# Deeper software pipeline for the attention phase: projections run two batches ahead, and the second layernorm and routing run two batches behind

A Trainium2 kernel in raw Bass, reviewed for correctness before it was run.

## The reference

~~~python
import numpy as np
import jax
import jax.numpy as jnp
def _softmax(x, axis=-1):
    return jax.nn.softmax(x, axis=axis)
def _gelu(x):
    return jax.nn.gelu(x, approximate=True)
def _silu(x):
    return jax.nn.silu(x)
def _sigmoid(x):
    return jax.nn.sigmoid(x)
def _layernorm(x, axis=-1, eps=1e-05):
    m = jnp.mean(x, axis=axis, keepdims=True)
    v = jnp.var(x, axis=axis, keepdims=True)
    return (x - m) / jnp.sqrt(v + eps)
def _scatter_add(tgt, idx, src, axis=0):
    return tgt.at[idx].add(src)
def _segment_sum(src, seg, n):
    return jax.ops.segment_sum(src, seg, n)
kernel_name = 'mk_xattn_ffn_d1_seqx_r4_1bffce'
def setup_inputs(seed: int=0):
    np.random.seed(seed)
    _w = jnp.asarray
    def _rec_inputs():
        import jax
        import jax.numpy as jnp
        _rk = jax.random.key(seed)
        x = -0.0002928 + 1 * jax.random.normal(jax.random.fold_in(_rk, 1), (16, 128, 256), jnp.float32)
        _lenS = 128 - jax.random.randint(jax.random.fold_in(_rk, 7), (16,), 0, max(1, 128 // 4) + 1, jnp.int32)
        _lenS2 = 128 - jax.random.randint(jax.random.fold_in(_rk, 8), (16,), 0, max(1, 128 // 4) + 1, jnp.int32)
        _ctx_1024P = jax.random.normal(jax.random.fold_in(_rk, 11), (16, 16, 256), jnp.float32)
        _ctx_1024c = jax.random.dirichlet(jax.random.fold_in(_rk, 511), 0.3 * jnp.ones((16,), jnp.float32), (16, 128))
        _ctx_1024t = jnp.einsum('bsk,bkd->bsd', _ctx_1024c, _ctx_1024P)
        _ctx_1024t = _ctx_1024t * jax.lax.rsqrt(jnp.mean(jnp.square(_ctx_1024t)) + 1e-12) * 0.953939
        ctx_1024 = -1.39393e-06 + 0.999914 * (_ctx_1024t + 0.3 * jax.random.normal(jax.random.fold_in(_rk, 611), (16, 128, 256), jnp.float32))
        return (x, ctx_1024)
    x, ctx_1024 = _rec_inputs()
    def _L0_xattn_setup():
        import jax, jax.numpy as jnp
        import numpy as np
        HIDDEN = 256
        HEADS = 16
        HEAD_DIM = HIDDEN // HEADS
        key = jax.random.key(seed)
        ks = jax.random.split(key, 11)
        B, S = (2, 512)
        s = 1.0 / np.sqrt(HIDDEN)
        return {'query': jax.random.normal(ks[0], (B, S, HIDDEN), jnp.float32), 'key': jax.random.normal(ks[1], (B, S, HIDDEN), jnp.float32), 'value': jax.random.normal(ks[2], (B, S, HIDDEN), jnp.float32), 'Wq': jax.random.normal(ks[3], (HIDDEN, HIDDEN), jnp.float32) * s, 'bq': jnp.zeros((HIDDEN,), jnp.float32), 'Wk': jax.random.normal(ks[4], (HIDDEN, HIDDEN), jnp.float32) * s, 'bk': jnp.zeros((HIDDEN,), jnp.float32), 'Wv': jax.random.normal(ks[5], (HIDDEN, HIDDEN), jnp.float32) * s, 'bv': jnp.zeros((HIDDEN,), jnp.float32), 'Wo': jax.random.normal(ks[6], (HIDDEN, HIDDEN), jnp.float32) * s, 'bo': jnp.zeros((HIDDEN,), jnp.float32)}
    _L0_xattn_all = _L0_xattn_setup()
    _L0_xattn_in = {k: v for k, v in _L0_xattn_all.items() if k in ('Wq', 'bq', 'Wk', 'bk', 'Wv', 'bv', 'Wo', 'bo')}
    del _L0_xattn_all
    def _L0_ffn_setup():
        import jax, jax.numpy as jnp
        import numpy as np
        B, S, H, F, E = (4, 512, 256, 1024, 8)
        key = jax.random.key(seed)
        ks = jax.random.split(key, 8)
        s = 1.0 / np.sqrt(H)
        sf = 1.0 / np.sqrt(F)
        return {'x': jax.random.normal(ks[0], (B, S, H), jnp.float32), 'wr': jax.random.uniform(ks[1], (H, E), jnp.float32, -s, s), 'br': jax.random.uniform(ks[2], (E,), jnp.float32, -s, s), 'w1': jax.random.uniform(ks[3], (E, H, F), jnp.float32, -s, s), 'b1': jax.random.uniform(ks[4], (E, F), jnp.float32, -s, s), 'w2': jax.random.uniform(ks[5], (E, F, H), jnp.float32, -sf, sf), 'b2': jax.random.uniform(ks[6], (E, H), jnp.float32, -sf, sf)}
    _L0_ffn_all = _L0_ffn_setup()
    _L0_ffn_in = {k: v for k, v in _L0_ffn_all.items() if k in ('wr', 'br', 'w1', 'b1', 'w2', 'b2')}
    del _L0_ffn_all
    return {'x': x, 'ctx_1024': ctx_1024, 'L0_xattn_Wq': _L0_xattn_in['Wq'], 'L0_xattn_bq': _L0_xattn_in['bq'], 'L0_xattn_Wk': _L0_xattn_in['Wk'], 'L0_xattn_bk': _L0_xattn_in['bk'], 'L0_xattn_Wv': _L0_xattn_in['Wv'], 'L0_xattn_bv': _L0_xattn_in['bv'], 'L0_xattn_Wo': _L0_xattn_in['Wo'], 'L0_xattn_bo': _L0_xattn_in['bo'], 'L0_ffn_wr': _L0_ffn_in['wr'], 'L0_ffn_br': _L0_ffn_in['br'], 'L0_ffn_w1': _L0_ffn_in['w1'], 'L0_ffn_b1': _L0_ffn_in['b1'], 'L0_ffn_w2': _L0_ffn_in['w2'], 'L0_ffn_b2': _L0_ffn_in['b2']}
def reference(x, ctx_1024, L0_xattn_Wq, L0_xattn_bq, L0_xattn_Wk, L0_xattn_bk, L0_xattn_Wv, L0_xattn_bv, L0_xattn_Wo, L0_xattn_bo, L0_ffn_wr, L0_ffn_br, L0_ffn_w1, L0_ffn_b1, L0_ffn_w2, L0_ffn_b2):
    import jax
    import jax.numpy as jnp
    def _L0_xattn_ref(query, key, value, Wq, bq, Wk, bk, Wv, bv, Wo, bo):
        import jax, jax.numpy as jnp
        import numpy as np
        HIDDEN = 256
        HEADS = 16
        HEAD_DIM = HIDDEN // HEADS
        B, S, _ = query.shape
        Q = query @ Wq.T + bq
        K = key @ Wk.T + bk
        V = value @ Wv.T + bv
        Q = Q.reshape(B, S, HEADS, HEAD_DIM).transpose(0, 2, 1, 3)
        K = K.reshape(B, S, HEADS, HEAD_DIM).transpose(0, 2, 1, 3)
        V = V.reshape(B, S, HEADS, HEAD_DIM).transpose(0, 2, 1, 3)
        scale = jnp.sqrt(jnp.float32(HEAD_DIM))
        energy = jnp.einsum('bhqd,bhkd->bhqk', Q, K) / scale
        attn = jax.nn.softmax(energy, axis=-1)
        x = jnp.einsum('bhqk,bhkd->bhqd', attn, V)
        x = x.transpose(0, 2, 1, 3).reshape(B, S, HIDDEN)
        return x @ Wo.T + bo
    def _L0_ffn_ref(x, wr, br, w1, b1, w2, b2):
        import jax, jax.numpy as jnp
        import numpy as np
        B, S, H, F, E = (4, 512, 256, 1024, 8)
        scores = jnp.einsum('bsh,he->bse', x, wr) + br
        expert_id = jnp.argmax(scores, axis=-1)
        h = jnp.einsum('bsh,ehf->ebsf', x, w1) + b1[:, None, None, :]
        h = jax.nn.gelu(h, approximate=False)
        y = jnp.einsum('ebsf,efh->ebsh', h, w2) + b2[:, None, None, :]
        one_hot = jax.nn.one_hot(expert_id, E, dtype=x.dtype)
        out = jnp.einsum('ebsh,bse->bsh', y, one_hot)
        return out
    x = x + _L0_xattn_ref(_layernorm(x, axis=-1), ctx_1024, ctx_1024, L0_xattn_Wq, L0_xattn_bq, L0_xattn_Wk, L0_xattn_bk, L0_xattn_Wv, L0_xattn_bv, L0_xattn_Wo, L0_xattn_bo)
    x = x + _L0_ffn_ref(_layernorm(x, axis=-1), L0_ffn_wr, L0_ffn_br, L0_ffn_w1, L0_ffn_b1, L0_ffn_w2, L0_ffn_b2)
    return x
_drawn_inputs = setup_inputs
def setup_inputs(seed=0):
    import zlib
    import numpy as np
    out = dict(_drawn_inputs(seed))
    spreads = {'L0_xattn_bq': (0.0, 0.1),
     'L0_xattn_bk': (0.0, 0.8),
     'L0_xattn_bv': (0.0, 0.1),
     'L0_xattn_bo': (0.0, 0.1)}
    factors = {'L0_ffn_b1': 5.143, 'L0_ffn_b2': 3.612}
    for name, (base, spread) in spreads.items():
        noise = np.random.default_rng([zlib.crc32(name.encode()), seed]).standard_normal(out[name].shape)
        drawn = base * np.exp(spread * noise) if base else spread * noise
        out[name] = jnp.asarray(drawn.astype(out[name].dtype))
    for name, factor in factors.items():
        out[name] = (out[name] * factor).astype(out[name].dtype)
    return out
~~~

## The kernel before

This version passed the check below.

Parts that the change does not touch are left out, as marked.

~~~python
from contextlib import ExitStack
import concourse.bass as bass
from concourse import mybir
ALU = mybir.AluOpType
ACT = mybir.ActivationFunctionType
AX_X = mybir.AxisListType.X
F32 = mybir.dt.float32
F16 = mybir.dt.float16
BF16 = mybir.dt.bfloat16
I32 = mybir.dt.int32
class Batch:
    def __init__(self, half, parity):
        self.half, self.p, self.n = half, parity, half * 2 + parity
def cross_attention_moe_kernel(nc, x, ctxT, wqT, bqT, wkT, bkT, wvT, bv, woT, bo, wr, br, w1, b1T, w2, b2, out):
    NB, S, D = x.shape
    P = 128
    KC = D // P
    HEADS = 16
    HD = D // HEADS
    HG = P // HD
    QUAD = 4
    NQ = HEADS // QUAD
    E, _, F = w1.shape
    FC = F // P
    NTOK = NB * S
    TILES = NTOK // P
    SLOTS = (NTOK + E * (P - 1)) // P
    SLOTS_W = SLOTS + SLOTS % 2
    EPS = 1e-5
    SCALE = float(HD) ** -0.5
    NEWTON_STEPS = 3
    NEWTON_OPS = 3 + 3 * NEWTON_STEPS
    RSQRT_MAGIC = 0x5F3759DF
    OUT_OF_BOUNDS = 2 * NTOK
    PARTS = 3
    PRODUCTS = PARTS * (PARTS + 1) // 2
    SR = PRODUCTS * HD
    SCAN = (NB - 1).bit_length()
    assert S == P and D == KC * P and E * TILES == P
    with ExitStack() as ctx:
        def sb(name, shape, dt=F32):
            return ctx.enter_context(nc.sbuf_tensor(name, shape, dt))
        def psum(name, shape, dt=F32):
            return ctx.enter_context(nc.psum_tensor(name, shape, dt))
        def sem(name):
            return ctx.enter_context(nc.semaphore(name))
# ... lines 47 to 112 left out
        PAD = E
# ... lines 114 to 138 left out
        y_sb = record[:, 0].rearrange("p (b d) -> p b d", b=2)
        x1_b2 = record[:, 1].rearrange("p (b d) -> p b d", b=2)
        b2_sb = stacks[:].rearrange("p o h c s -> p (o h c s)").bitcast(F32)[:, 0:E * D]
        banks = [psum(f"bank{i}", [P, 512]) for i in range(8)]
        S_BANK, O_BANK, T_BANK = banks[0:3], banks[3], banks[4:6]
        Y_BANK = banks[2:4]
        BANK_A, BANK_B = banks[6], banks[7]
        records = nc.dram_tensor("records", [NTOK, 2 * D], F32).ap()
        q_turn, k_turn = (nc.dram_tensor(n, [PARTS * HD, HG * KC * P], BF16).ap() for n in ("q_turn", "k_turn"))
        names = """consts_pool consts_dve wq_in wk_in wv_in wo_in wr_in bias_in w1_in w2_in b2_in
            xb_done k_split q_split k_parted q_parted k_turned q_turned k_stacked q_stacked k_ready v_ready v_taken xT_ready xT_taken q_ready q_taken
            stats1 aggr1 stats2 aggr2 newton xn_done xn2_done scores_ready max_done neg_done exp_done
            probsT_ready probsT_taken values_weighed recip_done recip_d_done rT_ready rT_taken oT_done
            y_ready x1_done x2T_ready x2T_taken logits_ready logits_taken
            onehot_done rank_ready seen_done code_done hot_done total_ready table ids_T_ready ids_T_done
            ids_ready ids_taken index_done slots_done
            idx_copied scattered xeT_ready xeT_taken h_ready h_taken hT_ready gelu_done ye_ready ye_done
            b2_done""".split()
        sm = {n: sem(n) for n in names}
        x_in = [sem("x_in0"), sem("x_in1")]
        ctx_in = [sem("ctx_in0"), sem("ctx_in1")]
        record_out = [sem("record_out0"), sem("record_out1")]
        gathered_in = [sem("gathered_in0"), sem("gathered_in1")]
        y_out = [sem("y_out0"), sem("y_out1")]
        STACKED = 16 * PARTS
        EARLY = range(NQ - 1)
        def held(eng, value):
            return value if isinstance(value, int) else eng.to_reg(value)
        def steps(eng, first, step, last):
            first()
            step(Batch(0, 0), Batch(0, 1), Batch(1, 0), None)
            step(Batch(0, 1), Batch(1, 0), Batch(1, 1), Batch(0, 0))
            step(Batch(1, 0), Batch(1, 1), Batch(2, 0), Batch(0, 1))
            with eng.Fori(1, NB // 2 - 2) as j:
                step(Batch(j, 1), Batch(j + 1, 0), Batch(j + 1, 1), Batch(j, 0))
                step(Batch(j + 1, 0), Batch(j + 1, 1), Batch(j + 2, 0), Batch(j, 1))
            h = NB // 2 - 1
            step(Batch(h - 1, 1), Batch(h, 0), Batch(h, 1), Batch(h - 1, 0))
            step(Batch(h, 0), Batch(h, 1), None, Batch(h - 1, 1))
            step(Batch(h, 1), None, None, Batch(h, 0))
            last(Batch(h, 1))
        def slots(eng, body):
            assert SLOTS % 2 == 1
            body(0, 0, 0)
            with eng.Fori(0, SLOTS // 2) as j:
                body(j * 2 + 1, 1, j)
                body(j * 2 + 2, 0, j + 1)
        block = ctx.enter_context(nc.Block())
        @block.sync
        def _(sp):
            def load(b):
                sp.dma_start(ctx_sb[:, b.p], ctxT[bass.ds(b.n, 1)].rearrange("o (c p) s -> p (o c) s", p=P)).then_inc(ctx_in[b.p], 16)
                sp.dma_start(x_sb[:, b.p], x[bass.ds(b.n, 1)].rearrange("o p d -> p (o d)")).then_inc(x_in[b.p], 16)
            def turn_parts(b, parts, turned, split, parted, turn, stacked):
                out = turned.rearrange("(t d) (h f) -> t h d f", t=PARTS, h=HG)
                for i in range(PARTS):
                    if i == 0:
                        first_part, before_it = held(sp, b.n + 1), held(sp, b.n * STACKED)
                        sp.wait_ge(sm[split], first_part)
                        if not (isinstance(b.n, int) and b.n == 0):
                            sp.wait_ge(sm[stacked], before_it)
                    else:
                        sp.wait_ge(sm[parted], b.n * PARTS + (i + 1))
                    sp.dma_start(out[i], parts[:, i]).then_inc(sm[turn], 16)
            def stack(b, dst, turned, turn, stacked, is_q):
                done, scored = held(sp, (b.n + 1) * STACKED), held(sp, b.n * NQ)
                sp.wait_ge(sm[turn], done)
                if not (isinstance(b.n, int) and b.n == 0):
                    sp.wait_ge(sm["scores_ready"], scored)
                row = 0
                for i in range(PARTS):
                    n = (PARTS - i) * HD
                    if is_q:
                        src = turned.rearrange("(t d) f -> t d f", t=PARTS)[i:i + 1].broadcast_to([PARTS - i, HD, HG * KC * P])
                    else:
                        src = turned[0:n]
                    sp.dma_start(dst[row:row + n].rearrange("p h c s -> p (h c s)"), src).then_inc(sm[stacked], 16)
                    row += n
            def make_stacks(b):
                turn_parts(b, q_parts, q_turn, "q_split", "q_parted", "q_turned", "q_stacked")
                turn_parts(b, k_parts, k_turn, "k_split", "k_parted", "k_turned", "k_stacked")
                stack(b, q_stack, q_turn, "q_turned", "q_stacked", True)
                stack(b, k_stack, k_turn, "k_turned", "k_stacked", False)
            def save_record(b):
                sp.wait_ge(sm["xn2_done"], b.n + 1)
                sp.dma_start(records[bass.ds(b.n * P, P), :], record[:, b.p]).then_inc(record_out[b.p], 16)
            def first():
                for b, names in ((Batch(0, 0), (("wk_in", wk_sb, wkT), ("wv_in", wv_sb, wvT), ("wq_in", wq_sb, wqT))),
                                 (Batch(0, 1), (("wo_in", wo_sb, woT),))):
                    load(b)
                    for name, dst, src in names:
                        sp.dma_start(dst[:], src.rearrange("(c p) n -> p c n", p=P)).then_inc(sm[name], 16)
                sp.dma_start(wr_sb[:], wr.rearrange("(c p) e -> p c e", p=P)).then_inc(sm["wr_in"], 16)
                make_stacks(Batch(0, 0))
            def step(b, nxt, after, prev):
                if after is not None:
                    sp.wait_ge(sm["v_ready"], b.n + 1)
                    sp.wait_ge(sm["xn_done"], b.n + 1)
                    sp.wait_ge(sm["xb_done"], b.n + 1)
                    load(after)
                if nxt is not None:
                    make_stacks(nxt)
                if prev is not None:
                    save_record(prev)
            def last(b):
                save_record(b)
                sp.dma_start(b2_sb, b2.rearrange("(o n) -> o n", o=1).broadcast_to([P, E * D])).then_inc(sm["b2_in"], 16)
            steps(sp, first, step, last)
        @block.gpsimd
        def _(pool):
            g = nc.gpsimd
            g.memset(v_diag[:], 0.0)
            g.memset(ident[:], 0.0)
            g.memset(before[:], 1.0)
            g.memset(ends[:], 0.0)
            g.memset(seen[:], 0.0).then_inc(sm["consts_pool"], 1)
            pool.wait_ge(sm["consts_pool"], 1)
            g.affine_select(out=ident[:], in_=ident[:], compare_op=ALU.not_equal, fill=1.0, base=0,
                            pattern=[[-1, P]], channel_multiplier=1)
            g.affine_select(out=before[:], in_=before[:], compare_op=ALU.is_ge, fill=0.0, base=-1,
                            pattern=[[1, P]], channel_multiplier=-1)
            g.memset(ones[:], 1.0)
# ... lines 261 to 263 left out
            g.iota(rev_i[:], pattern=[[-1, E]], base=E, channel_multiplier=0)
            g.iota(tok_i[:], pattern=[[P, NB]], base=1, channel_multiplier=1)
            g.iota(slot_i[:], pattern=[[1, SLOTS_W]], base=0, channel_multiplier=0).then_inc(sm["consts_pool"], 1)
            pool.wait_ge(sm["consts_pool"], 2)
            g.tensor_copy(iota_row[:], iota_i[:])
            g.tensor_copy(iota_part[:], iota_part_i[:])
# ... lines 270 to 272 left out
            def add_bo(b, used):
                pool.wait_ge(x_in[b.p], (b.half + 1) * 16)
                if used is not None:
                    pool.wait_ge(sm["x1_done"], used.n + 1)
                g.tensor_tensor(xb_sb[:, b.p], x_sb[:, b.p], bo_sb[:], ALU.add).then_inc(sm["xb_done"], 1)
            def split(b, whole, parts, split, parted):
                flat = whole[:].rearrange("p c s -> p (c s)")
                pool.wait_ge(sm[split], b.n + 1)
                g.tensor_tensor(flat, flat, parts[:, 0], ALU.subtract).then_inc(sm[parted], 1)
                pool.wait_ge(sm[parted], b.n * PARTS + 1)
                g.tensor_tensor(parts[:, 1], flat, zero[:].broadcast_to([P, KC * P]), ALU.add)\
                    .then_inc(sm[parted], 1)
                pool.wait_ge(sm[parted], b.n * PARTS + 2)
                g.tensor_tensor(parts[:, 2], flat, parts[:, 1], ALU.subtract).then_inc(sm[parted], 1)
            def first():
                b = Batch(0, 0)
                pool.wait_ge(sm["bias_in"], 16 * 6)
                split(b, kT, k_parts, "k_split", "k_parted")
                split(b, qT, q_parts, "q_split", "q_parted")
                add_bo(b, None)
            def step(b, nxt, after, prev):
                if nxt is not None:
                    split(nxt, qT, q_parts, "q_split", "q_parted")
                    split(nxt, kT, k_parts, "k_split", "k_parted")
                    add_bo(nxt, prev)
            steps(pool, first, step, lambda b: None)
            def scatter(s, p, j):
                if not (isinstance(j, int) and j == 0):
                    pool.wait_ge(y_out[p], j * 16)
                g.tensor_copy(s_idx[:, p], scatter_i[:, bass.ds(s, 1)]).then_inc(sm["scattered"], 1)
                count = held(pool, s + 1)
                pool.wait_ge(sm["index_done"], 2)
                pool.wait_ge(sm["scattered"], count)
                pool.wait_ge(sm["ye_done"], count)
                g.indirect_dma_start(out=out[:, :], out_offset=bass.IndirectOffsetOnAxis(ap=s_idx[:, p], axis=0),
                                     in_=y_sb[:, p], in_offset=None, bounds_check=NTOK - 1, oob_is_err=False)\
                    .then_inc(y_out[p], 16)
            def gather(s, p, wait_used=True):
                if wait_used:
                    pool.wait_ge(sm["b2_done"], s - 1)
                    pool.wait_ge(sm["xeT_taken"], s - 1)
                g.tensor_copy(g_idx[:, p], gather_i[:, bass.ds(s, 1)]).then_inc(sm["idx_copied"], 1)
                copied = held(pool, s + 1)
                pool.wait_ge(sm["index_done"], 2)
                pool.wait_ge(sm["idx_copied"], copied)
                g.indirect_dma_start(out=gathered[:, p], out_offset=None, in_=records[:, :],
                                     in_offset=bass.IndirectOffsetOnAxis(ap=g_idx[:, p], axis=0))\
                    .then_inc(gathered_in[p], 16)
            pool.wait_ge(sm["index_done"], 2)
            for p in range(2):
                pool.wait_ge(record_out[p], 16 * (NB // 2))
            gather(0, 0, False)
            gather(1, 1, False)
# ... lines 326 to 335 left out
            for s in range(done, SLOTS):
                if s + 2 < SLOTS:
                    gather(s + 2, s % 2)
                scatter(s, s % 2, s // 2)
            pool.wait_ge(y_out[0], 16 * ((SLOTS + 1) // 2))
            pool.wait_ge(y_out[1], 16 * (SLOTS // 2))
        @block.scalar
        def _(act):
# ... lines 344 to 352 left out
            def load_expert(b):
# ... lines 354 to 357 left out
                else:
                    act.dma_start(w2_sb[:, e].rearrange("p o c d -> p (o c) d"),
                                  w2[e].rearrange("o (c p) d -> p (o c) d", p=P)).then_inc(sm["w2_in"], 16)
            def exps(b, q):
                act.wait_ge(sm["neg_done"], b.n * NQ + (q + 1))
                for i in range(QUAD):
                    h = QUAD * q + i
# ... lines 365 to 367 left out
            def take_split(b, ready, turned, split, bank, bias, whole, parts):
# ... lines 369 to 376 left out
                ins.then_inc(sm[split], 1)
            def take_k(b):
                take_split(b, "k_ready", "k_turned", "k_split", BANK_B, bk_sb, kT, k_parts)
            def take_q(b):
                take_split(b, "q_ready", "q_turned", "q_split", BANK_A, bq_sb, qT, q_parts)
            def take_xT(b):
                act.wait_ge(sm["xT_ready"], b.n + 1)
                a.copy(xnT[:], BANK_A[:, 0:D].rearrange("p (c s) -> p c s", c=KC)).then_inc(sm["xT_taken"], 1)
            def take_x2T(b):
                act.wait_ge(sm["x2T_ready"], b.n + 1)
                a.copy(x2T[:], BANK_B[:, 0:D].rearrange("p (c s) -> p c s", c=KC)).then_inc(sm["x2T_taken"], 1)
            def take_probsT(b, q):
                act.wait_ge(sm["probsT_ready"], b.n * NQ + (q + 1))
                if q >= 2:
                    act.wait_ge(sm["values_weighed"], b.n * NQ + (q - 1))
                elif not (isinstance(b.n, int) and b.n == 0):
                    act.wait_ge(sm["values_weighed"], b.n * NQ + (q - 1))
                a.copy(probsT[:, q % 2], T_BANK[q % 2][:]).then_inc(sm["probsT_taken"], 1)
            def take_rT(b):
                act.wait_ge(sm["rT_ready"], b.n + 1)
                a.copy(recipsT[:], O_BANK[:, D:2 * D].rearrange("p (c s) -> p c s", c=KC)).then_inc(sm["rT_taken"], 1)
            def first():
                act.wait_ge(sm["bias_in"], 16 * 6)
                b = Batch(0, 0)
                take_k(b)
                take_xT(b)
                take_q(b)
                for q in EARLY:
                    exps(b, q)
            def step(b, nxt, after, prev):
                load_expert(b)
                if nxt is not None:
                    take_xT(nxt)
                exps(b, NQ - 1)
                if nxt is not None:
                    take_q(nxt)
                take_probsT(b, 0)
                if nxt is not None:
                    take_k(nxt)
                for q in range(1, NQ):
                    take_probsT(b, q)
                if nxt is not None:
                    exps(nxt, 0)
                if prev is not None:
                    take_x2T(prev)
                take_rT(b)
                if nxt is not None:
                    exps(nxt, 1)
                    exps(nxt, 2)
            def last(b):
                take_x2T(b)
            steps(act, first, step, last)
            with nc.scalar.register("slot_expert_act") as reg:
                def expert_gelu(s, p, j):
                    a.reg_load(reg, slot_e_i[0:1, bass.ds(s, 1)])
                    e = nc.s_assert_within(a.snap(reg), 0, E - 1)
                    for c in range(FC):
                        if c % 4 == 0:
                            act.wait_ge(sm["hT_ready"], s * 2 + (c // 4 + 1))
                        ins = a.activation(hT[:, c], T_BANK[c // 4][:, P * (c % 4):P * (c % 4 + 1)], ACT.Gelu,
                                           bias=b1_sb[:, bass.ds(e * FC + c, 1)])
                        if c % 4 == 3:
                            ins.then_inc(sm["gelu_done"], 1)
                act.wait_ge(sm["slots_done"], 1)
                slots(act, expert_gelu)
        @block.vector
        def _(dve):
            v = nc.vector
            LN2, LN1 = 0, 1
            def stats_of(src, col, name, count):
                count = held(dve, count)
# ... lines 448 to 451 left out
            def stats_x(b):
# ... lines 453 to 455 left out
                stats_of(x_sb[:, b.p], LN1, "1", b.n + 1)
            def inverse_roots(turn):
                n = [0]
                def link(ins):
# ... lines 460 to 465 left out
                for _ in range(NEWTON_STEPS):
# ... lines 467 to 469 left out
                    link(v.scalar_tensor_tensor(out=nw_y[:], in0=nw_u[:], scalar=1.5, in1=nw_y[:],
                                                op0=ALU.add, op1=ALU.mult))
            def normalize(dst, src, col, done):
                v.tensor_scalar(dst, src, mean_var[:, col, 0:1], nw_y[:, col:col + 1],
                                ALU.subtract, ALU.mult).then_inc(done, 1)
            def maxima(b, q):
                dve.wait_ge(sm["scores_ready"], b.n * NQ + (q + 1))
                hs = slice(QUAD * q, QUAD * (q + 1))
                v.tensor_reduce(row_max[:, hs], S_BANK[q % 3][:].rearrange("p (h k) -> p h k", k=P), AX_X,
                                ALU.max).then_inc(sm["max_done"], 1)
                dve.wait_ge(sm["max_done"], b.n * NQ + (q + 1))
                v.tensor_scalar(neg_max[:, hs], row_max[:, hs], -SCALE, None, ALU.mult).then_inc(sm["neg_done"], 1)
            def residual(b):
                dve.wait_ge(sm["y_ready"], b.n + 1)
                dve.wait_ge(sm["xb_done"], b.n + 1)
                if not isinstance(b.n, int) or b.n >= 2:
                    dve.wait_ge(record_out[b.p], b.half * 16)
                v.tensor_tensor(record[:, b.p, 0:D], BANK_A[:, 0:D], xb_sb[:, b.p], ALU.add)\
                    .then_inc(sm["x1_done"], 1)
                dve.wait_ge(sm["x1_done"], b.n + 1)
                stats_of(record[:, b.p, 0:D], LN2, "2", b.n + 1)
            def take_v(b):
                dve.wait_ge(sm["v_ready"], b.n + 1)
                for c in range(KC):
                    blocks = v_diag[:, b.p, c].rearrange("p h (i d) -> p (h i) d", d=HD)[:, ::HG + 1, :]
                    ins = v.tensor_tensor(blocks, BANK_B[:, P * c:P * (c + 1)].rearrange("p (h d) -> p h d", d=HD),
                                          bv_sb[:, P * c:P * (c + 1)].rearrange("p (h d) -> p h d", d=HD), ALU.add)
                ins.then_inc(sm["v_taken"], 1)
            def take_logits(b):
                dve.wait_ge(sm["logits_ready"], b.n + 1)
                v.tensor_tensor(logits[:, bass.ds(b.n, 1)].rearrange("p o e -> p (o e)"), BANK_A[:, 0:E], br_sb[:],
                                ALU.add).then_inc(sm["logits_taken"], 1)
            def reciprocals(b):
                dve.wait_ge(sm["exp_done"], (b.n + 1) * NQ)
                v.reciprocal(recips[:], sums[:, b.p]).then_inc(sm["recip_done"], 1)
                dve.wait_ge(sm["recip_done"], b.n + 1)
                v.tensor_copy(recips_d[:], recips[:].unsqueeze(2).broadcast_to([P, HEADS, HD]))\
                    .then_inc(sm["recip_d_done"], 1)
            def normalize_heads(b):
                dve.wait_ge(sm["rT_taken"], b.n + 1)
                dve.wait_ge(sm["values_weighed"], (b.n + 1) * NQ)
                v.tensor_tensor(oT[:, b.p], O_BANK[:, 0:D].rearrange("p (c s) -> p c s", c=KC), recipsT[:],
                                ALU.mult).then_inc(sm["oT_done"], 1)
            def first():
                v.memset(mean_var[:], 1.0).then_inc(sm["consts_dve"], 1)
                dve.wait_ge(sm["consts_dve"], 1)
                dve.wait_ge(sm["consts_pool"], 3)
                dve.wait_ge(sm["bias_in"], 16 * 6)
                b = Batch(0, 0)
                stats_x(b)
                dve.wait_ge(sm["aggr1"], 1)
                inverse_roots(0)
                normalize(xn[:], x_sb[:, 0], LN1, sm["xn_done"])
                take_v(b)
                stats_x(Batch(0, 1))
                dve.wait_ge(sm["aggr1"], 2)
                inverse_roots(1)
                dve.wait_ge(sm["xT_ready"], 1)
                normalize(xn[:], x_sb[:, 1], LN1, sm["xn_done"])
                for q in EARLY:
                    maxima(b, q)
            def step(b, nxt, after, prev):
                maxima(b, NQ - 1)
                if prev is not None:
                    residual(prev)
                if after is not None:
                    stats_x(after)
                    dve.wait_ge(sm["aggr1"], after.n + 1)
                if prev is not None:
                    dve.wait_ge(sm["aggr2"], prev.n + 1)
                inverse_roots(b.n + 2)
                if after is not None:
                    dve.wait_ge(sm["xT_ready"], b.n + 2)
                    normalize(xn[:], x_sb[:, after.p], LN1, sm["xn_done"])
                if nxt is not None:
                    take_v(nxt)
                if prev is not None:
                    normalize(record[:, prev.p, D:2 * D], record[:, prev.p, 0:D], LN2, sm["xn2_done"])
                reciprocals(b)
                if nxt is not None:
                    for q in EARLY:
                        maxima(nxt, q)
                normalize_heads(b)
                if prev is not None:
                    take_logits(prev)
            def last(b):
                residual(b)
                dve.wait_ge(sm["aggr2"], b.n + 1)
                inverse_roots(b.n + 3)
                normalize(record[:, b.p, D:2 * D], record[:, b.p, 0:D], LN2, sm["xn2_done"])
                take_logits(b)
            steps(dve, first, step, last)
            n = [0]
            def link(ins):
                n[0] += 1
                ins.then_inc(sm["table"], 1)
                dve.wait_ge(sm["table"], n[0])
            by_expert, by_place = [P, NB, E], [P, NB, P]
            dve.wait_ge(sm["logits_taken"], NB)
            link(v.tensor_reduce(best[:], logits[:], AX_X, ALU.max))
            link(v.tensor_tensor(keyed[:], logits[:], best[:].unsqueeze(2).broadcast_to(by_expert), ALU.is_equal))
            link(v.tensor_tensor(keyed[:], keyed[:], rev[:].unsqueeze(1).broadcast_to(by_expert), ALU.mult))
            link(v.tensor_reduce(key[:], keyed[:], AX_X, ALU.max))
            v.tensor_tensor(onehot[:], keyed[:], key[:].unsqueeze(2).broadcast_to(by_expert), ALU.is_equal)\
                .then_inc(sm["onehot_done"], 1)
            dve.wait_ge(sm["onehot_done"], 1)
            link(v.tensor_copy(seen[:, 0, 1:], onehot[:]))
            for k in range(SCAN):
                d = 1 << k
                link(v.tensor_tensor(seen[:, (k + 1) % 2, 1 + d:], seen[:, k % 2, 1 + d:],
                                     seen[:, k % 2, 1:NB + 1 - d], ALU.add))
                if k == SCAN - 1:
                    v.tensor_copy(seen[:, (k + 1) % 2, 1:1 + d], seen[:, k % 2, 1:1 + d]).then_inc(sm["seen_done"], 1)
                else:
                    link(v.tensor_copy(seen[:, (k + 1) % 2, 1:1 + d], seen[:, k % 2, 1:1 + d]))
            link(v.tensor_scalar(e_code[:], key[:], -float(TILES), float(E * TILES), ALU.mult, ALU.add))
# ... lines 586 to 670 left out
        def _(pe):
            t = nc.tensor
            def project_k(b):
                pe.wait_ge(ctx_in[b.p], (b.half + 1) * 16)
                for m in range(KC):
# ... lines 676 to 678 left out
                ins.then_inc(sm["k_ready"], 1)
            def project_v(b):
                for c in range(KC):
                    ins = t.matmul(BANK_B[:, 0:D], ctx_sb[:, b.p, c], wv_sb[:, c], start=(c == 0), stop=(c == KC - 1))
                ins.then_inc(sm["v_ready"], 1)
            def turn_x(b):
                pe.wait_ge(sm["xn_done"], b.n + 1)
                for c in range(KC):
                    ins = t.transpose(BANK_A[:, P * c:P * (c + 1)], xn[:, P * c:P * (c + 1)], ident[:])
                ins.then_inc(sm["xT_ready"], 1)
            def project_q(b):
                pe.wait_ge(sm["xT_taken"], b.n + 1)
                for m in range(KC):
# ... lines 692 to 694 left out
                ins.then_inc(sm["q_ready"], 1)
            def scores(b, qs):
                if qs[0] == 0:
                    pe.wait_ge(sm["q_stacked"], (b.n + 1) * STACKED)
                    pe.wait_ge(sm["k_stacked"], (b.n + 1) * STACKED)
                for q in qs:
                    if q == NQ - 1:
                        pe.wait_ge(sm["exp_done"], b.n * NQ + 1)
                    elif q == 0 and not (isinstance(b.n, int) and b.n == 0):
                        pe.wait_ge(sm["exp_done"], b.n * NQ)
                    for i in range(QUAD):
                        c, h = divmod(q * QUAD + i, HG)
                        ins = t.matmul(S_BANK[q % 3][:, P * i:P * (i + 1)], q_stack[0:SR, h, c], k_stack[0:SR, h, c],
                                       start=True, stop=True)
                    ins.then_inc(sm["scores_ready"], 1)
            def project_o(b):
                pe.wait_ge(sm["oT_done"], b.n + 1)
                for c in range(KC):
                    ins = t.matmul(BANK_A[:, 0:D], oT[:, b.p, c], wo_sb[:, c], start=(c == 0), stop=(c == KC - 1))
                ins.then_inc(sm["y_ready"], 1)
            def turn_x2(b):
                pe.wait_ge(sm["xn2_done"], b.n + 1)
                for c in range(KC):
                    ins = t.transpose(BANK_B[:, P * c:P * (c + 1)], record[:, b.p, D + P * c:D + P * (c + 1)], ident[:])
                ins.then_inc(sm["x2T_ready"], 1)
            def route(b):
                pe.wait_ge(sm["x2T_taken"], b.n + 1)
                for c in range(KC):
                    ins = t.matmul(BANK_A[:, 0:E], x2T[:, c], wr_sb[:, c], start=(c == 0), stop=(c == KC - 1))
                ins.then_inc(sm["logits_ready"], 1)
            def turn_probs(b, q):
                pe.wait_ge(sm["exp_done"], b.n * NQ + (q + 1))
                if not (isinstance(b.n, int) and b.n == 0 and q < 2):
                    pe.wait_ge(sm["probsT_taken"], b.n * NQ + q - 1)
                for i in range(QUAD):
                    ins = t.transpose(T_BANK[q % 2][:, P * i:P * (i + 1)], probs[:, QUAD * q + i], ident[:])
                ins.then_inc(sm["probsT_ready"], 1)
            def weigh_values(b, q):
                pe.wait_ge(sm["probsT_taken"], b.n * NQ + (q + 1))
                for i in range(QUAD):
                    c, h = divmod(q * QUAD + i, HG)
# ... lines 736 to 740 left out
                flat = recips_d[:].rearrange("p h d -> p (h d)")
                for c in range(KC):
                    ins = t.transpose(O_BANK[:, D + P * c:D + P * (c + 1)], flat[:, P * c:P * (c + 1)], ident[:])
                ins.then_inc(sm["rT_ready"], 1)
            def first():
                b = Batch(0, 0)
                pe.wait_ge(sm["consts_pool"], 3)
                pe.wait_ge(sm["wk_in"], 16)
                project_k(b)
                turn_x(b)
                pe.wait_ge(sm["wv_in"], 16)
                pe.wait_ge(sm["k_split"], 1)
                project_v(b)
                pe.wait_ge(sm["wq_in"], 16)
                project_q(b)
                scores(b, EARLY)
                pe.wait_ge(sm["wo_in"], 16)
                pe.wait_ge(sm["wr_in"], 16)
            def step(b, nxt, after, prev):
                early = isinstance(b.n, int) and b.n < 2
                scores(b, [NQ - 1])
                if nxt is not None:
                    if early:
                        pe.wait_ge(sm["q_split"], b.n + 1)
                    else:
                        pe.wait_ge(sm["logits_taken"], b.n - 1)
                    turn_x(nxt)
                turn_probs(b, 0)
                if nxt is not None:
                    project_q(nxt)
                    if early:
                        pe.wait_ge(sm["v_taken"], b.n + 1)
                    else:
                        pe.wait_ge(sm["x2T_taken"], b.n - 1)
                    project_k(nxt)
                turn_probs(b, 1)
                if prev is not None:
                    if nxt is not None:
                        pe.wait_ge(sm["q_split"], nxt.n + 1)
                    else:
                        pe.wait_ge(sm["logits_taken"], b.n - 1)
                    project_o(prev)
                pe.wait_ge(sm["v_taken"], b.n + 1)
                weigh_values(b, 0)
                if nxt is not None:
                    pe.wait_ge(sm["k_split"], nxt.n + 1)
                    project_v(nxt)
                turn_probs(b, 2)
                weigh_values(b, 1)
                turn_probs(b, 3)
                weigh_values(b, 2)
                if prev is not None:
                    if nxt is not None:
                        pe.wait_ge(sm["v_taken"], nxt.n + 1)
                    else:
                        pe.wait_ge(sm["x2T_taken"], b.n - 1)
                    turn_x2(prev)
                weigh_values(b, 3)
                turn_recips(b)
                if nxt is not None:
                    scores(nxt, EARLY)
                if prev is not None:
                    pe.wait_ge(sm["x1_done"], b.n)
                    route(prev)
            def last(b):
                pe.wait_ge(sm["logits_taken"], b.n)
                project_o(b)
                pe.wait_ge(sm["x2T_taken"], b.n)
                turn_x2(b)
                pe.wait_ge(sm["x1_done"], b.n + 1)
                route(b)
            steps(pe, first, step, last)
            pe.wait_ge(sm["onehot_done"], 1)
            t.matmul(BANK_B[:, 0:NB * E], before[:], onehot[:].rearrange("p b e -> p (b e)"), start=True, stop=False)
            pe.wait_ge(sm["seen_done"], 1)
            pe.wait_ge(sm["table"], 4 + 2 * SCAN)
            t.matmul(BANK_B[:, 0:NB * E], ones[:], seen[:, SCAN % 2, 0:NB].rearrange("p b e -> p (b e)"),
                     start=False, stop=True).then_inc(sm["rank_ready"], 1)
            t.matmul(BANK_A[:, 0:E], ones[:], seen[:, SCAN % 2, NB], start=True, stop=True).then_inc(sm["total_ready"], 1)
            for b in range(NB):
                pe.wait_ge(sm["hot_done"], 2 * b + 2)
                ins = t.matmul(BANK_B[:, 0:P], code_tok[:, b], place_hot[:, b], start=(b == 0), stop=(b == NB - 1))
            ins.then_inc(sm["ids_T_ready"], 1)
            pe.wait_ge(sm["ids_T_done"], 1)
            pe.wait_ge(sm["code_done"], 1)
# ... lines 826 to 830 left out
            def turn_xe(s, p, j):
                pe.wait_ge(gathered_in[p], (j + 1) * 16)
                if not (isinstance(s, int) and s == 0):
                    pe.wait_ge(sm["xeT_taken"], s)
                for c in range(KC):
# ... lines 836 to 891 left out
def kernel(x, ctx_1024, L0_xattn_Wq, L0_xattn_bq, L0_xattn_Wk, L0_xattn_bk, L0_xattn_Wv, L0_xattn_bv, L0_xattn_Wo,
# ... lines 893 to 897 left out
    E, F = np.asarray(L0_ffn_b1).shape
# ... lines 899 to 911 left out
    args = [nc.dram_tensor(f"in_{k}", v.shape, F32, kind="ExternalInput").ap() for k, v in arrays.items()]
    out = nc.dram_tensor("out", [x.shape[0] * x.shape[1], x.shape[2]], F32, kind="ExternalOutput").ap()
# ... lines 914 to 917 left out
~~~

## The change

The attention loop is restaged so that K and Q projections and the x transpose run for batch b+2 during step b, with V for b+1. The output projection and residual for b-1 move to the end of the step, and the second layernorm, x2 transpose and routing handle b-2 (`before`). This takes the projection off the critical path between successive score matmuls. The two shared banks, the scalar copies and the record saves are re-gated for the new order, with a longer prologue in `first` and a two-batch drain in `last`.

~~~diff
--- before.py
+++ after.py
@@ -164,20 +164,23 @@
         EARLY = range(NQ - 1)
         def held(eng, value):
             return value if isinstance(value, int) else eng.to_reg(value)
         def steps(eng, first, step, last):
+            def run(b, nxt, after, prev, before):
+                seq = [Batch(*v) if v is not None else None for v in (b, nxt, after, prev, before)]
+                step(*seq)
             first()
-            step(Batch(0, 0), Batch(0, 1), Batch(1, 0), None)
-            step(Batch(0, 1), Batch(1, 0), Batch(1, 1), Batch(0, 0))
-            step(Batch(1, 0), Batch(1, 1), Batch(2, 0), Batch(0, 1))
+            run((0, 0), (0, 1), (1, 0), None, None)
+            run((0, 1), (1, 0), (1, 1), (0, 0), None)
+            run((1, 0), (1, 1), (2, 0), (0, 1), (0, 0))
             with eng.Fori(1, NB // 2 - 2) as j:
-                step(Batch(j, 1), Batch(j + 1, 0), Batch(j + 1, 1), Batch(j, 0))
-                step(Batch(j + 1, 0), Batch(j + 1, 1), Batch(j + 2, 0), Batch(j, 1))
+                run((j, 1), (j + 1, 0), (j + 1, 1), (j, 0), (j - 1, 1))
+                run((j + 1, 0), (j + 1, 1), (j + 2, 0), (j, 1), (j, 0))
             h = NB // 2 - 1
-            step(Batch(h - 1, 1), Batch(h, 0), Batch(h, 1), Batch(h - 1, 0))
-            step(Batch(h, 0), Batch(h, 1), None, Batch(h - 1, 1))
-            step(Batch(h, 1), None, None, Batch(h, 0))
-            last(Batch(h, 1))
+            run((h - 1, 1), (h, 0), (h, 1), (h - 1, 0), (h - 2, 1))
+            run((h, 0), (h, 1), None, (h - 1, 1), (h - 1, 0))
+            run((h, 1), None, None, (h, 0), (h - 1, 1))
+            last(Batch(h, 0), Batch(h, 1))
         def slots(eng, body):
             assert SLOTS % 2 == 1
             body(0, 0, 0)
             with eng.Fori(0, SLOTS // 2) as j:
@@ -229,19 +232,20 @@
                     for name, dst, src in names:
                         sp.dma_start(dst[:], src.rearrange("(c p) n -> p c n", p=P)).then_inc(sm[name], 16)
                 sp.dma_start(wr_sb[:], wr.rearrange("(c p) e -> p c e", p=P)).then_inc(sm["wr_in"], 16)
                 make_stacks(Batch(0, 0))
-            def step(b, nxt, after, prev):
+            def step(b, nxt, after, prev, before):
                 if after is not None:
                     sp.wait_ge(sm["v_ready"], b.n + 1)
                     sp.wait_ge(sm["xn_done"], b.n + 1)
                     sp.wait_ge(sm["xb_done"], b.n + 1)
                     load(after)
                 if nxt is not None:
                     make_stacks(nxt)
-                if prev is not None:
-                    save_record(prev)
-            def last(b):
+                if before is not None:
+                    save_record(before)
+            def last(prev, b):
+                save_record(prev)
                 save_record(b)
                 sp.dma_start(b2_sb, b2.rearrange("(o n) -> o n", o=1).broadcast_to([P, E * D])).then_inc(sm["b2_in"], 16)
             steps(sp, first, step, last)
         @block.gpsimd
@@ -289,14 +293,14 @@
                 pool.wait_ge(sm["bias_in"], 16 * 6)
                 split(b, kT, k_parts, "k_split", "k_parted")
                 split(b, qT, q_parts, "q_split", "q_parted")
                 add_bo(b, None)
-            def step(b, nxt, after, prev):
+            def step(b, nxt, after, prev, before):
                 if nxt is not None:
                     split(nxt, qT, q_parts, "q_split", "q_parted")
                     split(nxt, kT, k_parts, "k_split", "k_parted")
                     add_bo(nxt, prev)
-            steps(pool, first, step, lambda b: None)
+            steps(pool, first, step, lambda prev, b: None)
             def scatter(s, p, j):
                 if not (isinstance(j, int) and j == 0):
                     pool.wait_ge(y_out[p], j * 16)
                 g.tensor_copy(s_idx[:, p], scatter_i[:, bass.ds(s, 1)]).then_inc(sm["scattered"], 1)
@@ -396,35 +400,37 @@
                 act.wait_ge(sm["rT_ready"], b.n + 1)
                 a.copy(recipsT[:], O_BANK[:, D:2 * D].rearrange("p (c s) -> p c s", c=KC)).then_inc(sm["rT_taken"], 1)
             def first():
                 act.wait_ge(sm["bias_in"], 16 * 6)
-                b = Batch(0, 0)
-                take_k(b)
-                take_xT(b)
-                take_q(b)
+                for b in (Batch(0, 0), Batch(0, 1)):
+                    take_k(b)
+                    take_xT(b)
+                    take_q(b)
                 for q in EARLY:
-                    exps(b, q)
-            def step(b, nxt, after, prev):
+                    exps(Batch(0, 0), q)
+            def step(b, nxt, after, prev, before):
                 load_expert(b)
-                if nxt is not None:
-                    take_xT(nxt)
+                take_probsT(b, 0)
                 exps(b, NQ - 1)
-                if nxt is not None:
-                    take_q(nxt)
-                take_probsT(b, 0)
-                if nxt is not None:
-                    take_k(nxt)
-                for q in range(1, NQ):
-                    take_probsT(b, q)
+                take_probsT(b, 1)
+                if after is not None:
+                    take_xT(after)
+                take_probsT(b, 2)
+                if after is not None:
+                    take_k(after)
+                take_probsT(b, 3)
+                if after is not None:
+                    take_q(after)
                 if nxt is not None:
                     exps(nxt, 0)
-                if prev is not None:
-                    take_x2T(prev)
+                if before is not None:
+                    take_x2T(before)
                 take_rT(b)
                 if nxt is not None:
                     exps(nxt, 1)
                     exps(nxt, 2)
-            def last(b):
+            def last(prev, b):
+                take_x2T(prev)
                 take_x2T(b)
             steps(act, first, step, last)
             with nc.scalar.register("slot_expert_act") as reg:
                 def expert_gelu(s, p, j):
@@ -527,37 +533,42 @@
                 dve.wait_ge(sm["xT_ready"], 1)
                 normalize(xn[:], x_sb[:, 1], LN1, sm["xn_done"])
                 for q in EARLY:
                     maxima(b, q)
-            def step(b, nxt, after, prev):
+            def step(b, nxt, after, prev, before):
                 maxima(b, NQ - 1)
-                if prev is not None:
-                    residual(prev)
+                if nxt is not None:
+                    take_v(nxt)
                 if after is not None:
                     stats_x(after)
                     dve.wait_ge(sm["aggr1"], after.n + 1)
-                if prev is not None:
-                    dve.wait_ge(sm["aggr2"], prev.n + 1)
+                if before is not None:
+                    dve.wait_ge(sm["aggr2"], before.n + 1)
                 inverse_roots(b.n + 2)
                 if after is not None:
                     dve.wait_ge(sm["xT_ready"], b.n + 2)
                     normalize(xn[:], x_sb[:, after.p], LN1, sm["xn_done"])
-                if nxt is not None:
-                    take_v(nxt)
-                if prev is not None:
-                    normalize(record[:, prev.p, D:2 * D], record[:, prev.p, 0:D], LN2, sm["xn2_done"])
+                if before is not None:
+                    normalize(record[:, before.p, D:2 * D], record[:, before.p, 0:D], LN2, sm["xn2_done"])
+                    dve.wait_ge(sm["xn2_done"], before.n + 1)
                 reciprocals(b)
                 if nxt is not None:
                     for q in EARLY:
                         maxima(nxt, q)
                 normalize_heads(b)
                 if prev is not None:
-                    take_logits(prev)
-            def last(b):
-                residual(b)
-                dve.wait_ge(sm["aggr2"], b.n + 1)
-                inverse_roots(b.n + 3)
-                normalize(record[:, b.p, D:2 * D], record[:, b.p, 0:D], LN2, sm["xn2_done"])
+                    residual(prev)
+                if before is not None:
+                    take_logits(before)
+            def last(prev, b):
+                for i, c in enumerate((prev, b)):
+                    if c is b:
+                        residual(b)
+                    dve.wait_ge(sm["aggr2"], c.n + 1)
+                    inverse_roots(b.n + 3 + i)
+                    normalize(record[:, c.p, D:2 * D], record[:, c.p, 0:D], LN2, sm["xn2_done"])
+                    dve.wait_ge(sm["xn2_done"], c.n + 1)
+                take_logits(prev)
                 take_logits(b)
             steps(dve, first, step, last)
             n = [0]
             def link(ins):
@@ -752,63 +763,79 @@
                 pe.wait_ge(sm["k_split"], 1)
                 project_v(b)
                 pe.wait_ge(sm["wq_in"], 16)
                 project_q(b)
+                nxt = Batch(0, 1)
+                pe.wait_ge(sm["v_taken"], 1)
+                project_k(nxt)
+                pe.wait_ge(sm["q_split"], 1)
+                turn_x(nxt)
+                project_q(nxt)
                 scores(b, EARLY)
                 pe.wait_ge(sm["wo_in"], 16)
                 pe.wait_ge(sm["wr_in"], 16)
-            def step(b, nxt, after, prev):
-                early = isinstance(b.n, int) and b.n < 2
+            def step(b, nxt, after, prev, before):
+                start = b.n if isinstance(b.n, int) else NB
                 scores(b, [NQ - 1])
-                if nxt is not None:
-                    if early:
-                        pe.wait_ge(sm["q_split"], b.n + 1)
-                    else:
-                        pe.wait_ge(sm["logits_taken"], b.n - 1)
-                    turn_x(nxt)
                 turn_probs(b, 0)
                 if nxt is not None:
-                    project_q(nxt)
-                    if early:
-                        pe.wait_ge(sm["v_taken"], b.n + 1)
+                    if start < 3:
+                        pe.wait_ge(sm["k_split"], b.n + 2)
                     else:
-                        pe.wait_ge(sm["x2T_taken"], b.n - 1)
-                    project_k(nxt)
+                        pe.wait_ge(sm["x2T_taken"], b.n - 2)
+                    project_v(nxt)
                 turn_probs(b, 1)
+                if after is not None:
+                    if start < 2:
+                        pe.wait_ge(sm["q_split"], b.n + 2)
+                    elif start < 3:
+                        pe.wait_ge(sm["x1_done"], b.n - 1)
+                    else:
+                        pe.wait_ge(sm["logits_taken"], b.n - 2)
+                    turn_x(after)
                 if prev is not None:
-                    if nxt is not None:
-                        pe.wait_ge(sm["q_split"], nxt.n + 1)
-                    else:
-                        pe.wait_ge(sm["logits_taken"], b.n - 1)
-                    project_o(prev)
-                pe.wait_ge(sm["v_taken"], b.n + 1)
+                    pe.wait_ge(sm["oT_done"], b.n)
                 weigh_values(b, 0)
-                if nxt is not None:
-                    pe.wait_ge(sm["k_split"], nxt.n + 1)
-                    project_v(nxt)
                 turn_probs(b, 2)
+                if after is not None:
+                    pe.wait_ge(sm["v_taken"], nxt.n + 1)
+                    project_k(after)
                 weigh_values(b, 1)
                 turn_probs(b, 3)
+                if after is not None:
+                    project_q(after)
                 weigh_values(b, 2)
-                if prev is not None:
-                    if nxt is not None:
+                if nxt is not None:
+                    scores(nxt, EARLY)
+                if before is not None:
+                    if after is not None:
+                        pe.wait_ge(sm["k_split"], after.n + 1)
+                    elif nxt is not None:
                         pe.wait_ge(sm["v_taken"], nxt.n + 1)
                     else:
-                        pe.wait_ge(sm["x2T_taken"], b.n - 1)
-                    turn_x2(prev)
+                        pe.wait_ge(sm["x2T_taken"], b.n - 2)
+                    turn_x2(before)
                 weigh_values(b, 3)
                 turn_recips(b)
-                if nxt is not None:
-                    scores(nxt, EARLY)
                 if prev is not None:
+                    if after is not None:
+                        pe.wait_ge(sm["q_split"], after.n + 1)
+                    else:
+                        pe.wait_ge(sm["logits_taken"], b.n - 2)
+                    project_o(prev)
+                if before is not None:
                     pe.wait_ge(sm["x1_done"], b.n)
-                    route(prev)
-            def last(b):
-                pe.wait_ge(sm["logits_taken"], b.n)
+                    route(before)
+            def last(prev, b):
+                pe.wait_ge(sm["logits_taken"], prev.n)
                 project_o(b)
+                pe.wait_ge(sm["x2T_taken"], prev.n)
+                turn_x2(prev)
+                pe.wait_ge(sm["x1_done"], b.n + 1)
+                route(prev)
                 pe.wait_ge(sm["x2T_taken"], b.n)
                 turn_x2(b)
-                pe.wait_ge(sm["x1_done"], b.n + 1)
+                pe.wait_ge(sm["logits_taken"], b.n)
                 route(b)
             steps(pe, first, step, last)
             pe.wait_ge(sm["onehot_done"], 1)
             t.matmul(BANK_B[:, 0:NB * E], before[:], onehot[:].rearrange("p b e -> p (b e)"), start=True, stop=False)
~~~

## The check

The check is the build for the chip, then a run in the instruction-level simulator with its race detector on. The run must end, and the outputs must be finite and agree with the reference within bounds. The ways it can end:

A. it passes
B. a data race: two accesses to the same memory (SBUF, PSUM or DRAM) that nothing orders, a PSUM bank conflict among them
C. a semaphore race: a wait that different increments can meet, or an increment or clear that is not ordered with a wait and can change what the wait sees
D. deadlock or hang: instructions wait on each other for ever, whether the build finds the cycle, the simulator stops, or the run times out
E. NaN or inf turns up in an output or on the way
F. wrong values: finite, but they differ from the reference by more than the check allows
G. a read of memory that was never written or still holds another tile's data, or an access out of bounds
H. the build refuses the kernel: no space, an operand or instruction that the hardware rules do not allow, or a check of the builder such as low-precision accumulation
I. the chip stops the program with an error

## The review, before the run

Notation: step n has b = n, nxt = n+1, after = n+2, prev = n-1, before = n-2. NB = 16, and the `Fori` covers n = 3..12.

**BANK_A (highest risk).** The PE order in a step is `turn_x(n+2)`, `project_q(n+2)`, `project_o(n-1)`, `route(n-2)`.
- `project_q` waits for xT_taken n+3.
- `project_o` waits for `q_split` n+3.
- `route` waits for `x1_done` n.
- The next step's `turn_x` waits for `logits_taken` b.n-2, which is exactly the last `route`.
- Head: n = 0 and 1 gate on q_split 2 and 3. n = 2 gates on x1_done 1, because step 1 ends with `project_o(0)` and no route.
- Tail: n = 14 and 15 gate `project_o` on logits_taken 12 and 13, matching route(11) and route(12). `last` uses 14, then x1_done 16, then logits_taken 15.

**BANK_B.** The order is `project_v(n+1)`, `project_k(n+2)`, `turn_x2(n-2)`.
- The gates are x2T_taken n-2 (k_split n+2 while n < 3), v_taken n+2 and k_split n+3.
- At n = 14 the x2 transpose gates on v_taken 16. At n = 15 it gates on x2T_taken 13.
- Every PE write therefore follows the ScalarE or VectorE read of the preceding contents. The Trainium skill's PSUM page makes any overlap in a bank and quadrant an error, so exact counts matter; they agree.

**O_BANK and v_diag.** The old protection came from `project_o(prev)`, which has moved. It is replaced by `pe.wait_ge(sm["oT_done"], b.n)` before `weigh_values(b, 0)`. The removed v_taken wait is covered one step earlier by `pe.wait_ge(sm["v_taken"], nxt.n + 1)`; the `elif nxt` arm covers batch 15.

**S_BANK, probs, neg_max.** Scores for n+1 still wait for exp_done 4(n+1). `exps(nxt, 0)` still follows all four `take_probsT`, so probs is free.

**VectorE self-hazards.** `residual(prev)` overwrites mean_var column LN2 after `normalize(before)` reads it. The new `dve.wait_ge(sm["xn2_done"], before.n + 1)` orders them. The skill's VectorE page says program order alone does not protect dependent operations. Newton turns are 0, 1, 2..17, 18, 19, with no gap.

**record.** `residual(n-1)` waits for record_out at half*16. That needs the save of n-3, issued in SP step n-1. The x2 half is rewritten only after `take_logits` two batches earlier. Saves total eight per parity.

**Single buffers.** xn is guarded by xT_ready n+2. xnT is guarded by ScalarE having already consumed q_ready. x2T is guarded by PE order, since `turn_x2` follows the previous `route`. oT and xb_sb, which are not single but indexed by `b.p`, are guarded by y_ready and x1_done.

**Loads.** The load of n+2 waits on v_ready, xn_done and xb_done at n+1. `project_k(n)` precedes `project_v(n)` on the PE, so ctx_sb is free.

**Deadlock.**
- `take_k(n+2)` needs batch n+1 turned. That needs splits from ScalarE step n-1, plus SP step n passing xb_done n+1, which needs residual(n-2) from VectorE step n-1. All are earlier work.
- Within a step, `turn_x(n+2)` needs `take_v(n+1)`, whose `project_v` precedes it on PE.
- `take_x2T(before)` precedes `take_rT(b)` on ScalarE, as `turn_x2` precedes `turn_recips` on PE.
- `residual(prev)` precedes `take_logits(before)`, as `project_o` precedes `route`.
- In `first`, `take_k(1)` needs k_turned 48. SP reaches it once `take_q(0)` has run, which comes earlier on ScalarE.
- `last` drains in a consistent order on all engines.

**Other checks.** The `before` parameter shadows the SBUF constant only inside `step` and `run`; the later `before[:]` still names the tensor. `Batch(j - 1, 1)` has half at least 0. No shape, dtype or arithmetic changes, so the numerics are unchanged.

**Least trust.** The omitted bodies of take_split and stats_x deserve least trust, since calling take_split a batch earlier relies on count-based waits inside. Even so, `turn_x(n+1)` now precedes scores(n), so `maxima` itself implies the earlier xn_done.

Chances: A 87%, B 5%, C 1%, D 3%, E 0.5%, F 1.5%, G 0.5%, H 1%, I 0.5%.
Forecast: A.

## The result

The version passed the check.

## Which parts matter

Each of these was run through the same check:

- the change without its part at lines 538 to 547 (from `if prev is not None:`) of the kernel before: failed with a data race ("PsumBankConflict: PSUM bank conflict (core 0): PE WRITE(bank7) and the earlier DVE READ(bank7) both use PSUM bank 7, partitions 0-31, and nothing orders them: the earlier instruction is DVE instruction #60 and engine PE is only synchronized with DVE instructions through #58. Two engines may not access one 2048-byte PSUM bank within the same 32-partition quadrant at the same time, reads included and whether or not their bytes overlap (here partitions 0-127 on DVE and 0-127 on PE): the bank is one single-ported RAM per partition and the hardware does not a")

## Why

The restaging holds because, counted from the code, each reuse of a shared buffer comes after a wait that covers its new neighbour. One run with a part left out bears on this. The rest is counted from the code and was not run separately.

**BANK_B and `take_v` (the part that was run).** Lines 538 to 547 of the kernel before take `take_v(nxt)` out of its old place. They also switch the `aggr2` wait and the second normalize from `prev` to `before`, and add the `xn2_done` wait. The early `take_v(nxt)` after `maxima(b, NQ - 1)` belongs to another part. Undoing only these lines leaves `take_v(nxt)` twice in each step that has a `nxt`.

In step 0 the first copy raises `v_taken` to 2. That satisfies `pe.wait_ge(sm["v_taken"], nxt.n + 1)`, so `project_k(after)` may write bank 7 while the second copy still reads it.

The numbers in the message fit, if `stats_of` issues two instructions (its lines are left out) and waits are not numbered.
- `first` has 1 + 2 + 12 + 1 + 2 + 2 + 12 + 1 + 6 = 39 VectorE instructions.
- Step 0 adds two maxima (41), `take_v` (43), statistics (45), Newton (57) and the normalize of `xn` (58). The duplicate `take_v` is then 59 and 60.
- PE knows of 58 because `turn_x(after)` waits on `xn_done`. It has no wait that covers 60.

In the full change one `take_v` per batch makes the `v_taken` count exact.

**The `before` retiming.** `residual(prev)` now comes near the end of the step, after `normalize_heads(b)`, and produces the statistics that the next step uses, so the wait must read `dve.wait_ge(sm["aggr2"], before.n + 1)`. With `prev`, step 1 would place the wait for `aggr2` ≥ 1 ahead of `residual(Batch(0, 0))` in VectorE's own code. The waiter would then block its only producer. That was not seen: the shown run stopped on the bank conflict in step 0.

**The rest of BANK_B.** The next step's `project_v` waits for `x2T_taken` at `b.n - 2`, the count reached by the previous step's `turn_x2`. Steps 0 to 2 have no earlier `turn_x2`, so they wait for `k_split` at `b.n + 2`. From step 3 on, `route` at the end of the step before has already waited for the same `x2T_taken` count, so this gate repeats an order that PE has.

**BANK_A.** The order is `turn_x(n+2)`, `project_q(n+2)`, `project_o(n-1)`, `route(n-2)`, gated on `xT_taken`, `q_split` n+3 and `x1_done` n. The next `turn_x` waits for `logits_taken` at `b.n - 2`. Step 2 uses `x1_done` 1, because step 1 ends with `project_o(0)` and no route.

**O_BANK.** `project_o(prev)` used to supply the `oT_done` wait before values were weighed. Since it moved to the end, `pe.wait_ge(sm["oT_done"], b.n)` was written out before `weigh_values(b, 0)`. It states the order directly. PE also passes waits that VectorE meets only after `normalize_heads` of the previous batch, `xn_done` in `turn_x(after)` and, from step 3 on, `x1_done` before the previous step's `route`, so nothing shown says that dropping it would fail.

**mean_var.** `residual(prev)` refills column LN2 later in the step that normalizes `before`. The wait `dve.wait_ge(sm["xn2_done"], before.n + 1)` orders the two. The failing run also lacked this line but stopped on something else, so whether it is needed alone is not settled.

**Tail.** `last` normalizes batch 14 before `residual` of batch 15 refills LN2. Its Newton turns are 18 and 19, following 17.

## On a chip

The Trainium skill's page "PSUM — Partial Sum Buffer" says a bank collision on the chip raises an error and corrupts data; the simulator pass and the counts in the code argue that none is reachable here, but no chip run is shown. Nothing shown says whether the deeper pipeline is faster.

## The review in hindsight

The forecast was right. The deciding step was counting the PE gates on both shared banks from head to tail, and in particular "The gates are x2T_taken n-2 (k_split n+2 while n < 3), v_taken n+2 and k_split n+3." The run with a part left out fails at the `v_taken` n+2 gate. A second `take_v` there makes the count stop meaning that the bank has been read.

One support is looser than it sounds. For the `xn2_done` wait the review leans on the VectorE page to say that program order "does not protect dependent operations". That page measured a read after a write, while the place in question overwrites `mean_var` after a read. The conclusion that the wait orders the two still stands, but the page does not show that it is required.

The review counted waits closely and increments less explicitly. It did not state that `take_v` runs exactly once per batch after the move, which is the property the failing run broke.

## What to carry to other kernels

When an operation moves within a software pipeline, check that it was removed from its old place as well as added to the new one. A duplicate reader that increments the same semaphore lets the consumer's wait pass after the first copy, and the second copy can then race with the next write to the bank. For each shared PSUM bank, list the uses in their new order with the count that each gate needs, including the first and last trips, because the Trainium skill's PSUM page makes a same-bank, same-quadrant overlap of two engines an error even for reads.
